# A change to a kernel

A Trainium2 kernel in raw Bass. Each change is traced through the code before it is run; then its result is given, and at the end why.

## The inputs

From the reference program:

~~~python
kernel_name = 'mk_xattn_ffn_d4_seqx_r8_1b00a1'
~~~

The reference program's inputs, by name, type and shape:

~~~text
x: float32 [32, 56, 128]
ctx_1024: float32 [32, 1500, 128]
mask_BxS2_ik0: int32 [32, 1500]
mask_BxS2_bk0: bool [32, 1500]
L0_xattn_Wq: float32 [128, 128]
L0_xattn_bq: float32 [128]
L0_xattn_Wk: float32 [128, 128]
L0_xattn_bk: float32 [128]
L0_ffn_gate_w: float32 [8, 128]
L0_ffn_gate_b: float32 [8]
L0_ffn_w1: float32 [8, 512, 128]
L0_ffn_b1: float32 [8, 512]
L0_ffn_w2: float32 [8, 128, 512]
L0_ffn_b2: float32 [8, 128]
L1_xattn_Wq: float32 [128, 128]
L1_xattn_bq: float32 [128]
L1_xattn_Wk: float32 [128, 128]
L1_xattn_bk: float32 [128]
L1_xattn_Wv: float32 [128, 128]
L1_xattn_bv: float32 [128]
L1_xattn_Wo: float32 [128, 128]
L1_xattn_bo: float32 [128]
L1_ffn_gate_w: float32 [128, 8]
L1_ffn_gate_b: float32 [8]
L1_ffn_w1: float32 [8, 128, 512]
L1_ffn_b1: float32 [8, 512]
L1_ffn_w2: float32 [8, 512, 128]
L1_ffn_b2: float32 [8, 128]
L2_xattn_w_q: float32 [128, 128]
L2_xattn_w_k: float32 [128, 128]
L2_xattn_w_v: float32 [128, 128]
L2_xattn_w_o: float32 [128, 128]
L2_ffn_w1: float32 [128, 512]
L2_ffn_b1: float32 [512]
L2_ffn_w2: float32 [512, 128]
L2_ffn_b2: float32 [128]
L3_xattn_ln_x_w: float32 [128]
L3_xattn_ln_x_b: float32 [128]
L3_xattn_ln_l_w: float32 [128]
L3_xattn_ln_l_b: float32 [128]
L3_xattn_Wq: float32 [128, 512]
L3_xattn_Wkv: float32 [128, 1024]
L3_xattn_q_scale: float32 [64]
L3_xattn_k_scale: float32 [64]
L3_xattn_Wo: float32 [512, 128]
L3_xattn_ln_o_w: float32 [128]
L3_xattn_ln_o_b: float32 [128]
L3_ffn_gate_w: float32 [2, 128]
L3_ffn_w1: float32 [2, 128, 512]
L3_ffn_b1: float32 [2, 512]
L3_ffn_w2: float32 [2, 512, 128]
L3_ffn_b2: float32 [2, 128]
L3_ffn_sw1: float32 [128, 512]
L3_ffn_sb1: float32 [512]
L3_ffn_sw2: float32 [512, 128]
L3_ffn_sb2: float32 [128]
~~~

## The kernel

This version passes the check below. Parts that the changes do not touch are left out, as marked.

~~~python
from contextlib import ExitStack
import concourse.bass as bass
from concourse import mybir
F32 = mybir.dt.float32
F32R = mybir.dt.float32r
I32 = mybir.dt.int32
ALU = mybir.AluOpType
ACT = mybir.ActivationFunctionType
AX = mybir.AxisListType
B, SQ, D = 32, 56, 128
SK = 1500
KT = 12
KP = SK // KT
TOK = B * SQ
NCH = 4
CH = TOK // NCH
NKC = 3
KC = SK // NKC
E, HID = 8, 512
# ... lines 20 to 22 left out
NG, HG = 2, 8
GF = HG * DK
GC = HG * SQ
HQ = H16 * SQ
RW = 2 * SQ
RT = HQ // RW
H8, DH = 8, 64
HQ3 = H8 * SQ
# ... lines 31 to 52 left out
def wait(eng, sem, value):
    if not isinstance(value, int) or value > 0:
        eng.wait_ge(sem, value)
# ... lines 56 to 63 left out
def clear(nc, sems):
    with nc.Block() as block:
        @block.gpsimd
        def _(pool):
            for sem in sems:
                pool.sem_clear(sem)
# ... lines 70 to 89 left out
def layer_norm(nc, s, name, src, dst, weight=None, bias=None, add_to=None):
# ... lines 91 to 95 left out
    def cols(t, c):
# ... lines 97 to 100 left out
        block = ctx.enter_context(nc.Block())
# ... lines 102 to 177 left out
def attention_one_head(nc, s, a):
    with ExitStack() as ctx:
        def sb(name, shape, dt=F32):
            return ctx.enter_context(nc.sbuf_tensor(f"a0_{name}", shape, dt))
        sems = []
        def sem(name):
            sems.append(ctx.enter_context(nc.semaphore(f"a0_{name}")))
            return sems[-1]
# ... lines 186 to 194 left out
        probs = [sb(f"probs{u}", [KP, KT, SQ]) for u in range(2)]
        prob_sum = sb("prob_sum", [KP, 2, SQ])
# ... lines 197 to 204 left out
        q_taken, rounded, rows_made, max_made, max_turned, shift_made = (
            sem(n) for n in ("q_taken", "rounded", "rows_made", "max_made", "max_turned", "shift_made"))
        scores_made, probs_made, summed, out_made, max_raised, inverted, scaled, added = (
# ... lines 208 to 210 left out
        block = batches.enter_context(nc.Block())
# ... lines 212 to 235 left out
        def _(pe):
# ... lines 237 to 250 left out
            def scores(b, u):
                wait(pe, probs_made, b - 1)
                for h in range(2):
                    for t in range(HALF):
                        nc.tensor.matmul(s.ps[0:KP, 3 + 2 * u + h, t * SQ:(t + 1) * SQ], ctx_T[u][:, h * HALF + t, :],
                                         q_b[u][:, :], start=(t == 0), stop=False, skip_group_check=True)
                pe.wait_ge(shift_made, b + 1)
                for h in range(2):
                    mm = nc.tensor.matmul(s.ps[0:KP, 3 + 2 * u + h, 0:HALF * SQ], s.ones[0:1, 0:KP],
                                          bcast(shift[:, u, :], HALF, 1), start=False, stop=True,
                                          skip_group_check=True)
                mm.then_inc(scores_made, 1)
# ... lines 263 to 296 left out
        def _(dve):
# ... lines 298 to 315 left out
            def sums(b, u):
                dve.wait_ge(probs_made, b + 1)
                wait(dve, out_made, b - 1)
                nc.vector.tensor_reduce(prob_sum[:, u, :], probs[u][:, :, :].rearrange("p t q -> p q t"), AX.X,
                                        ALU.add).then_inc(summed, 1)
            def outputs(b):
# ... lines 322 to 324 left out
                wait(dve, added, b)
                nc.vector.tensor_tensor(delta[:, :], s.ps[:, 7, 64:64 + SQ], inv[:, :], ALU.mult).then_inc(scaled, 1)
                dve.wait_ge(scaled, b + 1)
                nc.vector.tensor_tensor(s.x_T[:, batch_of(b)], s.x_T[:, batch_of(b)], delta[:, :], ALU.add)\
                    .then_inc(added, 1)
# ... lines 330 to 349 left out
        clear(nc, sems)
def mixture(nc, s, a, layer, norm, top2):
    with ExitStack() as ctx:
        def sb(name, shape, dt=F32):
            return ctx.enter_context(nc.sbuf_tensor(f"{layer}f_{name}", shape, dt))
        sems = []
        def sem(name):
            sems.append(ctx.enter_context(nc.semaphore(f"{layer}f_{name}")))
            return sems[-1]
        w1, w2 = sb("w1", [D, E * HID]), sb("w2", [D, E * HT * D])
        moe_loaded = sem("moe_loaded")
# ... lines 361 to 382 left out
        logits_made, gates_ready, step, exps_made, bias_made, rank_made = (
            sem(n) for n in ("logits_made", "gates_ready", "step", "exps_made", "bias_made", "rank_made"))
        with nc.Block() as block:
            @block.tensor
            def _(pe):
# ... lines 388 to 394 left out
                pe.wait_ge(bias_made, 2)
# ... lines 396 to 404 left out
            def _(act):
                if top2:
                    act.wait_ge(exps_made, 1)
                    nc.scalar.activation(best[:, :, :], best[:, :, :], ACT.Exp).then_inc(exps_made, 1)
            @block.gpsimd
            def _(pool):
                nc.gpsimd.memset(b1_blocks[:, :, :, :], 0.0).then_inc(bias_made, 1)
# ... lines 412 to 414 left out
            def _(dve):
# ... lines 416 to 420 left out
                dve.wait_ge(bias_made, 1)
                for e in range(E):
                    ins = nc.vector.tensor_copy(b1_blocks[:, e, :, e], b1[:, e, :])
                ins.then_inc(bias_made, 1)
# ... lines 425 to 436 left out
                if top2:
                    nc.vector.tensor_tensor(best[:, :, :], logits[:, :, :], bcast(row_max[:, :], E, 2), ALU.subtract)\
                        .then_inc(exps_made, 1)
                    chain(nc.vector.scalar_tensor_tensor(logits[:, :, :], won[:, :, :], -1e38, logits[:, :, :],
                                                         ALU.mult, ALU.add))
                    dve.wait_ge(exps_made, 2)
# ... lines 443 to 457 left out
        hidden_made, hidden_taken, out_made, out_taken, spread_made, spread_taken = (
            sem(n) for n in ("hidden_made", "hidden_taken", "out_made", "out_taken", "spread_made", "spread_taken"))
        start_at_one(nc, [spread_taken, hidden_taken, out_taken, out_made])
        NT = E * HT
        with nc.Block() as block:
            @block.tensor
            def _(pe):
                with pe.Fori(0, NCH) as c:
                    def spread_weights(e):
# ... lines 467 to 471 left out
                        mm.then_inc(spread_made, 1)
# ... lines 473 to 497 left out
            def _(act):
                with act.Fori(0, NCH) as c:
                    for e in range(E):
                        act.wait_ge(spread_made, c * E + e + 1)
# ... lines 502 to 508 left out
            def _(dve):
                with dve.Fori(0, NCH) as c:
                    for n in range(NT):
# ... lines 512 to 518 left out
                        nc.vector.scalar_tensor_tensor(hidden[:, n % 4, :], s.ps[:, n % 4, 0:CH],
                                                       neg_b1[:, e, n % HT:n % HT + 1], spread[:, e % 2, :],
                                                       ALU.max, ALU.mult).then_inc(hidden_taken, 1)
                    dve.wait_ge(out_made, 1 + c * NT + NT)
                    nc.vector.tensor_tensor(s.x_T[:, bass.ds(c * CH, CH)], s.x_T[:, bass.ds(c * CH, CH)],
                                            s.ps[:, 4, 0:CH], ALU.add).then_inc(out_taken, 1)
        clear(nc, sems)
def attention_16_heads(nc, s, a, layer, masked, biased):
    with ExitStack() as ctx:
        def sb(name, shape, dt=F32):
            return ctx.enter_context(nc.sbuf_tensor(f"{layer}a_{name}", shape, dt))
        def sem(name):
            return ctx.enter_context(nc.semaphore(f"{layer}a_{name}"))
        wq, wk = sb("wq", [D, NG, 2, GF]), sb("wk", [D, NG, 2, GF])
        wv = sb("wv", [D, D])
# ... lines 534 to 551 left out
        probs = [sb(f"probs{u}", [KP, HQ]) for u in range(2)]
# ... lines 553 to 560 left out
        prep_loaded, zeroed, cut, prep = sem("prep_loaded"), sem("zeroed"), sem("cut"), sem("prep")
        with nc.Block() as block:
# ... lines 563 to 580 left out
            def _(dve):
# ... lines 582 to 586 left out
                nc.vector.tensor_tensor(group_mask[:, :], head_mask[:, 0:HG], head_mask[:, HG:], ALU.add).then_inc(prep, 1)
                nc.vector.tensor_copy(sum_rows[:, :, :], bcast(s.ident[:, DK:D:32], 32, 2)).then_inc(prep, 1)
            @block.sync
            def _(sp):
# ... lines 591 to 594 left out
                sp.dma_start(wv[:, :], a[f"{layer}_WvT"]).then_inc(prep_loaded, 16)
# ... lines 596 to 619 left out
        loaded = [sem("even_loaded"), sem("odd_loaded")]
        (q_split, qd_made, masks_made, k_both_made, k_hi_made, k_lo_made, scratch_dve, scratch_act, k_rows,
         max_made, max_turned, max_split, row_moved, scores_made, probs_made, probs_used, acc_taken, sums_made,
         inverted, normed, products) = (
            sem(n) for n in ("q_split", "qd_made", "masks_made", "k_both_made", "k_hi_made", "k_lo_made", "scratch_dve", "scratch_act", "k_rows", "max_made", "max_turned", "max_split",
# ... lines 625 to 658 left out
        block = batches.enter_context(nc.Block())
        @block.sync
        def _(sp):
# ... lines 662 to 671 left out
            def move_rows(b, u):
                sp.wait_ge(max_split, b * 2 + 2)
                wait(sp, scores_made, b * KT - KT)
                for k, part in enumerate((max_hi, max_lo)):
                    for g in range(NG):
                        sp.dma_start(q_shift[g][u][GF + k:GF + k + 1, :].bitcast(F32),
                                     part[g * (RT // 2):(g + 1) * (RT // 2), u, :].bitcast(F32)).then_inc(row_moved, 16)
# ... lines 679 to 692 left out
        def _(pool):
            def take_queries(b, u, g):
                for n, (part, dst) in enumerate(((q[g], q_both[g][u][:, :]), (q_lo[g], q_shift[g][u][0:GF, :]))):
                    rows = dst.shape[0]
                    nc.gpsimd.tensor_tensor(dst.rearrange("p (h q) -> p h q", h=HG),
                                            bcast(part[:, batch_of(b)], HG, 1), bcast(group_mask[0:rows, :], SQ, 2),
                                            ALU.mult).then_inc(qd_made, 1)
                    pool.wait_ge(qd_made, b * 4 + 2 * g + n + 1)
            def take_keys_lo(b, u, n):
                pool.wait_ge(k_both_made, b * NK + n + 1)
                lo = k_both[n % 2][u][GF:, n // 2 * KC:(n // 2 + 1) * KC]
                nc.gpsimd.tensor_tensor(lo, k_full[n % 2][GF:, :], lo.bitcast(F32), ALU.subtract).then_inc(k_lo_made, 1)
# ... lines 705 to 716 left out
        def _(pe):
            def keys_product(b, u, i, n):
                if n == 0:
                    pe.wait_ge(loaded[u], i * (16 * NL) + 16 * NL)
                wait_for_bank(pe, b, ("keys", n))
                k = n // 2
                nc.tensor.matmul(s.ps[:, bank(("keys", n)), 0:KC], wk[:, n % 2].rearrange("i r f -> i (r f)"),
                                 ctx_T[u][:, :, :].rearrange("d t p -> d (t p)")[:, k * KC:(k + 1) * KC],
                                 start=True, stop=True).then_inc(products, 1)
# ... lines 726 to 741 left out
            def turn(b, u):
                pe.wait_ge(max_made, b + 1)
                wait(pe, normed, b - 2)
                nc.tensor.transpose(s.ps[0:RT, 7, 0:RW], max_col[:, u, :], s.ident[0:RW, 0:RW]).then_inc(max_turned, 1)
# ... lines 746 to 755 left out
            def spread_sums(b, split):
                pe.wait_ge(acc_taken, b * 4 + 4)
                pe.wait_ge(max_split, split)
                nc.tensor.matmul(s.ps[:, 7, 256:256 + 4 * SQ], sum_rows[:, :, :].rearrange("p j i -> p (j i)"),
                                 acc[:, :], start=True, stop=True).then_inc(sums_made, 1)
# ... lines 761 to 801 left out
        def _(act):
            def take_keys(b, u, n):
                act.wait_ge(scratch_dve, b * ND + emptied_by_dve(("keys", n)))
                wait(act, scores_made, b * KT - KT)
                cols = slice(n // 2 * KC, (n // 2 + 1) * KC)
                nc.scalar.activation(k_both[n % 2][u][:, cols], k_full[n % 2][:, :], ACT.Copy).then_inc(k_both_made, 1)
                nc.scalar.activation(k_hi[n % 2][u][0:GF, cols], k_full[n % 2][0:GF, :], ACT.Copy).then_inc(k_hi_made, 1)
# ... lines 809 to 841 left out
        def _(dve):
            for n in range(NG * NCH):
                g, c = n // NCH, n % NCH
                cols, rounded = slice(c * CH, (c + 1) * CH), q_both[c // 2][c % 2]
                if g:
                    dve.wait_ge(q_split, 2 * (n - NCH) + 2)
                nc.vector.tensor_copy(rounded[0:GF, :], q[g][0:GF, cols]).then_inc(q_split, 1)
# ... lines 849 to 851 left out
            def empty_keys(b, n):
                g, cols = n % 2, slice(n // 2 * KC, (n // 2 + 1) * KC)
# ... lines 854 to 857 left out
                if masked:
                    nc.vector.scalar_tensor_tensor(k_full[n % 2][:, :], product, bias_k[:, g:g + 1], valid_row[:, cols],
                                                   ALU.add, ALU.mult).then_inc(scratch_dve, 1)
# ... lines 861 to 863 left out
            def empty_rows(b, u, n):
                t, k, g = rows_of(n)
                scores, best = s.ps[0:RW, bank(("rows", n)), 0:KC], chunk_max[:, u, t, k:k + 1]
                dve.wait_ge(k_rows, b * ROWS + n + 1)
                if masked:
                    nc.vector.memset(carrier[:, n:n + 1], 0.0)
                    nc.vector.tensor_tensor_reduce(scores, scores, neg_row[0:RW, k * KC:(k + 1) * KC], 1.0, -3e38,
                                                   ALU.add, ALU.max, best).then_inc(scratch_dve, 1)
                else:
                    nc.vector.tensor_reduce(best, scores, AX.X, ALU.max).then_inc(scratch_dve, 1)
            def prepare(b, u, i):
# ... lines 875 to 891 left out
                nc.vector.tensor_reduce(max_col[:, u, :], chunk_max[:, u, :, :], AX.X, ALU.max, negate=True)\
                    .then_inc(max_made, 1)
            def split(b, u):
# ... lines 895 to 898 left out
                nc.vector.tensor_tensor(max_lo[:, u, :], s.ps[0:RT, 7, 0:RW], max_hi[:, u, :].bitcast(F32), ALU.subtract)\
                    .then_inc(max_split, 1)
            def norm(b):
                dve.wait_ge(sums_made, b + 1)
                nc.vector.reciprocal(inv[:, :], s.ps[:, 7, 256:256 + 4 * SQ]).then_inc(inverted, 1)
                dve.wait_ge(inverted, b + 1)
                nc.vector.tensor_tensor(heads_out[:, :, batch_of(b)], acc[:, :].rearrange("p (c q) -> p c q", c=4),
                                        inv[:, :].rearrange("p (c q) -> p c q", c=4), ALU.mult).then_inc(normed, 1)
# ... lines 907 to 915 left out
                norm(b - 1)
                norm(b)
            one_ahead(dve, first, step, end)
        batches.close()
        output_projection(nc, s, layer, heads_out, wo_quad, bv_quad, bias[:, 0:1])
def output_projection(nc, s, name, heads_out, wo_quad, bv_quad, bias):
    with ExitStack() as ctx:
        biased, product_made, added = (ctx.enter_context(nc.semaphore(f"{name}_{n}"))
                                       for n in ("biased", "product_made", "added"))
        block = ctx.enter_context(nc.Block())
        @block.tensor
        def _(pe):
            for c in range(NCH):
                pe.wait_ge(biased, c + 1)
                for g in range(4):
                    mm = nc.tensor.matmul(s.ps[:, c, 0:CH], wo_quad[:, g, :], heads_out[:, g, c * CH:(c + 1) * CH],
                                          start=(g == 0), stop=(g == 3))
                mm.then_inc(product_made, 1)
        @block.gpsimd
        def _(pool):
            for c in range(NCH):
                cols = heads_out[:, :, c * CH:(c + 1) * CH]
                nc.gpsimd.tensor_tensor(cols, cols, bcast(bv_quad[:, :], CH, 2), ALU.add).then_inc(biased, 1)
        @block.vector
        def _(dve):
            for c in range(NCH):
                dve.wait_ge(product_made, c + 1)
                nc.vector.scalar_tensor_tensor(s.x_T[:, c * CH:(c + 1) * CH], s.ps[:, c, 0:CH], bias,
                                               s.x_T[:, c * CH:(c + 1) * CH], ALU.add, ALU.add).then_inc(added, 1)
def quantized(nc, s, a):
    with ExitStack() as ctx:
        def sb(name, shape, dt=F32):
            return ctx.enter_context(nc.sbuf_tensor(f"q2_{name}", shape, dt))
        def sem(name):
            return ctx.enter_context(nc.semaphore(f"q2_{name}"))
        w1, w2, b1, b2 = sb("w1", [D, HID]), sb("w2", [D, HT, D]), sb("b1", [D, HT]), sb("b2", [D, 1])
        quarter = sb("quarter", [D, 1])
# ... lines 953 to 956 left out
        ready, hidden_made, scaled, step, cells, ends, sloped, out_made = (
            sem(n) for n in ("ready", "hidden_made", "scaled", "step", "cells", "ends", "sloped", "out_made"))
        start_at_one(nc, [scaled, step, out_made])
        STEPS = 12
        block = ctx.enter_context(nc.Block())
# ... lines 962 to 986 left out
        def _(pool):
            with pool.Fori(0, NCH) as c:
                pool.wait_ge(ends, c * 2 + 2)
                nc.gpsimd.tensor_tensor(y1[:, :, :], y1[:, :, :], y0[:, :, :], ALU.subtract).then_inc(sloped, 1)
                pool.wait_ge(sloped, c * 2 + 1)
                pool.wait_ge(step, 1 + c * STEPS + 5)
                nc.gpsimd.tensor_tensor(y1[:, :, :], y1[:, :, :], clamped[:, :, :], ALU.mult).then_inc(sloped, 1)
        @block.vector
        def _(dve):
            nc.vector.memset(quarter[:, :], 0.25).then_inc(ready, 1)
            nc.vector.tensor_scalar(b1[:, :], b1[:, :], 256.0, None, ALU.mult).then_inc(ready, 1)
            nc.vector.tensor_scalar(b2[:, :], b2[:, :], 256.0, None, ALU.mult).then_inc(ready, 1)
# ... lines 999 to 1023 left out
def routed(nc, s, a):
    NE = 3
    with ExitStack() as ctx:
        def sb(name, shape, dt=F32):
            return ctx.enter_context(nc.sbuf_tensor(f"r3_{name}", shape, dt))
        def sem(name):
            return ctx.enter_context(nc.semaphore(f"r3_{name}"))
# ... lines 1031 to 1040 left out
        ready, gates_made, second_taken, route, hidden_made, hidden_taken, out_made, out_taken = (
            sem(n) for n in ("ready", "gates_made", "second_taken", "route", "hidden_made", "hidden_taken",
# ... lines 1043 to 1045 left out
        block = ctx.enter_context(nc.Block())
# ... lines 1047 to 1091 left out
        def _(dve):
            nc.vector.tensor_copy(gates[:, :, :], bcast(gate[:, :], D, 2)).then_inc(ready, 1)
            nc.vector.tensor_reduce(bias[:, :], b2[:, :], AX.X, ALU.add).then_inc(ready, 1)
            dve.wait_ge(ready, 2)
            with dve.Fori(0, NCH) as c:
# ... lines 1097 to 1101 left out
                nc.vector.tensor_tensor(routed_x[:, 0, :], routed_x[:, 1, :], chunk, ALU.mult).then_inc(route, 1)
                dve.wait_ge(route, 1 + c * 3 + 2)
                nc.vector.tensor_tensor(routed_x[:, 1, :], chunk, routed_x[:, 0, :], ALU.subtract).then_inc(route, 1)
                dve.wait_ge(out_made, 1 + c * NT + NT)
                nc.vector.scalar_tensor_tensor(s.x_T[:, bass.ds(c * CH, CH)], s.ps[:, 4, 0:CH], bias[:, 0:1],
                                               s.x_T[:, bass.ds(c * CH, CH)], ALU.add, ALU.add).then_inc(out_taken, 1)
def attention_latents(nc, s, a):
    with ExitStack() as ctx:
        def sb(name, shape, dt=F32):
            return ctx.enter_context(nc.sbuf_tensor(f"l3_{name}", shape, dt))
        def sem(name):
            return ctx.enter_context(nc.semaphore(f"l3_{name}"))
        NP = 4
        affine = sb("affine", [D, 6])
        latents = sb("latents", [D, TOK])
# ... lines 1117 to 1122 stand in the diff
        load(nc, s, [(affine[:, k:k + 1], a[f"L3_{n}"]) for k, n in
                           enumerate(("ln_x_w", "ln_x_b", "ln_l_w", "ln_l_b", "ln_o_w", "ln_o_b"))] +
             [(wq[:, :], a["L3_Wq"]), (wk[:, :], a["L3_Wk"]), (wkT[:, :, :], a["L3_WkT"]), (wv[:, :], a["L3_Wv"]),
              (wo[:, :, :], a["L3_Wo"]), (bx_rows[:, :], a["L3_bx_row"].broadcast_to([SQ, D]))])
        layer_norm(nc, s, "l3l", s.xn, latents, affine[:, 2:3], affine[:, 3:4])
        with ExitStack() as sub:
            def tmp(name, shape, dt=F32):
                return sub.enter_context(nc.sbuf_tensor(f"l3_{name}", shape, dt))
            masks = tmp("masks", [KP, B, KT], mybir.dt.uint8)
            scales = tmp("scales", [D, 2])
            head_sel, head_selT = tmp("head_sel", [D, NP, H8]), tmp("head_selT", [H8, NP, D])
            squares = tmp("squares", [D, NP, CH])
            inv = tmp("q_inv", [H8, CH])
            load(nc, s, [(masks[:, :, :], a["mask_B"].rearrange("b (p t) -> p b t", t=KT)), (scales[0:DH, 0:1], a["L3_q_scale"]),
                                (scales[DH:D, 0:1], a["L3_q_scale"]), (scales[0:DH, 1:2], a["L3_k_scale"]),
                                (scales[DH:D, 1:2], a["L3_k_scale"])])
            made, step, q_made, squared, norms_made, std, spread_made = (
                sub.enter_context(nc.semaphore(f"l3q_{n}")) for n in
                ("made", "step", "q_made", "squared", "norms_made", "std", "spread_made"))
            with nc.Block() as block:
                @block.gpsimd
                def _(pool):
# ... lines 1145 to 1147 left out
                    nc.gpsimd.affine_select(out=head_sel[:, :, :], in_=head_sel[:, :, :], compare_op=ALU.is_ge, fill=0.0,
                                            base=0, pattern=[[D, NP], [-DH, H8]], channel_multiplier=1).then_inc(made, 1)
                    nc.gpsimd.affine_select(out=head_selT[:, :, :], in_=head_selT[:, :, :], compare_op=ALU.is_ge,
                                            fill=0.0, base=0, pattern=[[D, NP], [1, D]], channel_multiplier=-DH)\
# ... lines 1152 to 1156 left out
                    nc.gpsimd.affine_select(out=head_selT[:, :, :], in_=head_selT[:, :, :], compare_op=ALU.is_ge,
                                            fill=0.0, base=DH - 1, pattern=[[-D, NP], [-1, D]],
                                            channel_multiplier=DH).then_inc(made, 1)
                @block.tensor
                def _(pe):
                    pe.wait_ge(made, 6)
                    for c in range(NCH):
# ... lines 1164 to 1175 left out
                        for j in range(NP):
                            if j:
                                pe.wait_ge(q_made, 4 * c + j)
                            nc.tensor.matmul(s.ps[:, 5, 0:CH], head_selT[:, j, :], inv[:, :], start=True, stop=True)\
                                .then_inc(spread_made, 1)
                @block.scalar
                def _(act):
                    for c in range(NCH):
                        act.wait_ge(norms_made, 2 * c + 1)
                        nc.scalar.activation(squares[:, :, :], s.ps[:, 0:NP, 0:CH], ACT.Square).then_inc(squared, 1)
                        act.wait_ge(norms_made, 2 * c + 2)
                        if c:
                            act.wait_ge(spread_made, 4 * c)
                        nc.scalar.activation(inv[:, :], s.ps[0:H8, 4, 0:CH], ACT.Sqrt).then_inc(std, 1)
                @block.vector
                def _(dve):
                    nc.vector.tensor_scalar(neg_cols[:, :, :], masks[:, :, :], 0.0, NEVER, ALU.is_equal, ALU.mult)\
                        .then_inc(step, 1)
                    nc.vector.scalar_tensor_tensor(scales[:, 0:1], scales[:, 0:1], 8.0, scales[:, 1:2], ALU.mult,
                                                   ALU.mult).then_inc(step, 1)
                    for c in range(NCH):
# ... lines 1197 to 1200 left out
                        nc.vector.reciprocal(inv[:, :], inv[:, :]).then_inc(step, 1)
                        nc.vector.tensor_scalar(q[:, :, c * CH:(c + 1) * CH], s.ps[:, 0:NP, 0:CH], scales[:, 0:1],
                                                None, ALU.mult).then_inc(step, 1)
                        dve.wait_ge(step, 2 + 3 * c + 3)
                        for j in range(NP):
# ... lines 1206 to 1212 stand in the diff
                for j in range(NP):
# ... lines 1214 to 1219 stand in the diff
                                          stop=(j == NP - 1))
# ... lines 1221 to 1226 stand in the diff
                nc.vector.tensor_copy(out_bias[:, :], s.ps[:, 1, 0:1]).then_inc(bias_taken, 1)
        T = KT + 1
        NG = KT // 4
        raw = [sb(f"ctx_N{u}", [KP, KT, D]) for u in range(2)]
        z = [sb(f"z{u}", [KP, KT, D]) for u in range(2)]
        stats, moments, rstd = sb("stats", [KP, KT, 6]), sb("moments", [KP, 4, KT]), sb("rstd", [KP, KT])
        mean_rstd = sb("mean_rstd", [KP, KT])
        xnT = [sb(f"xnT{u}", [D, SK + SQ]) for u in range(2)]
        lat_N = [sb(f"lat_N{u}", [SQ, D]) for u in range(2)]
        squares = sb("k_squares", [KP, 2, HID])
        norms = sb("norms", [KP, KT + 1, H8])
        inv_norms = sb("inv_norms", [KP, KT + 1, H8])
        q_blocks = sb("q_blocks", [D, NP, 2, SQ])
        G = sb("G", [D, HQ3])
        neg = [sb(f"neg{u}", [KP, KT]) for u in range(2)]
        S = sb("S", [KP, KT + 1, HQ3])
        top = sb("top", [KP, HQ3])
# ... lines 1244 to 1262 stand in the diff
        def rows(t):
            return KP if t < KT else SQ
        batches = ExitStack()
        block = batches.enter_context(nc.Block())
        def staged(eng, first, step, last):
# ... lines 1268 to 1287 left out
        def _(pool):
            def queries(b):
                wait(pool, G_made, b)
                for half in range(2):
                    r = slice(half * DH, (half + 1) * DH)
                    nc.gpsimd.tensor_copy(q_blocks[r, :, half, :], q[r, :, batch_of(b)]).then_inc(qb_made, 1)
                    pool.wait_ge(qb_made, b * 2 + half + 1)
            def take_latents(b, u):
# ... lines 1296 to 1301 stand in the diff
                    r = rows(t)
                    nc.gpsimd.tensor_tensor(S[0:r, t, :], S[0:r, t, :], shift[0:r, :], ALU.add).then_inc(shifted, 1)
            def first():
                nc.gpsimd.memset(q_blocks[:, :, :, :], 0.0).then_inc(blocks_zeroed, 1)
                pool.wait_ge(blocks_zeroed, 1)
# ... lines 1307 to 1314 stand in the diff
                    queries(b + 2)
            def last(b, u, i):
                subtract_maxima(b)
            staged(pool, first, step, last)
        @block.tensor
        def _(pe):
            def turn_context(b, u, g):
# ... lines 1322 to 1327 left out
                if g < NG:
                    for t in range(4):
                        mm = nc.tensor.transpose(s.ps[:, g % 2, t * KP:(t + 1) * KP], z[u][:, 4 * g + t, :],
                                                 s.ident[0:KP, 0:KP])
                    mm.then_inc(turned, 1)
                else:
                    nc.tensor.transpose(s.ps[0:SQ, NG % 2, 0:D], xnT[u][:, SK:], s.ident[:, :]).then_inc(lat_turned, 1)
# ... lines 1335 to 1337 left out
            def key_product(b, u, t):
# ... lines 1339 to 1344 left out
                nc.tensor.matmul(s.ps[0:rows(t), t % 2, 0:HID], xnT[u][:, t * KP:t * KP + rows(t)], wk[:, :],
                                 start=True, stop=True).then_inc(k_made, 1)
            def queries_through_keys(b):
                pe.wait_ge(qb_made, b * 2 + 2)
                wait(pe, maxed, b)
                for j in range(NP):
                    mm = nc.tensor.matmul(s.ps[:, 4, j * 2 * SQ:(j + 1) * 2 * SQ], wkT[:, j, :],
                                          q_blocks[:, j, :, :].rearrange("p h q -> p (h q)"), start=True, stop=True,
                                          skip_group_check=True)
                mm.then_inc(G_made, 1)
            def score_product(b, u, t):
# ... lines 1356 to 1358 left out
                nc.tensor.matmul(s.ps[0:rows(t), 2 + t % 2, 0:HQ3], xnT[u][:, t * KP:t * KP + rows(t)], G[:, :],
                                 start=True, stop=True).then_inc(raw_made, 1)
            def turn_maxima(b):
                pe.wait_ge(topped, b * KT + KT)
                wait(pe, y_taken, b)
                for j in range(NP):
                    mm = nc.tensor.transpose(s.ps[0:2 * SQ, 4, j * KP:(j + 1) * KP], top[:, j * 2 * SQ:(j + 1) * 2 * SQ],
                                             s.ident[0:KP, 0:KP])
                mm.then_inc(top_turned, 1)
            def spread_maxima(b):
                pe.wait_ge(diag_made, b + 1)
# ... lines 1370 to 1400 stand in the diff
                for j in range(NP):
                    mm = nc.tensor.matmul(s.ps[:, 4, 0:SQ], wo[:, j, :], heads[:, j, :], start=(j == 0), stop=(j == NP - 1))
                mm.then_inc(y_made, 1)
            def scores(b, u, more, between):
                for t in range(T):
                    if more and t == T - 1:
                        latents_may_turn(b + 1)
                    score_product(b, u, t)
                    if t in between:
                        between[t]()
                    if more and t >= T - 1 - NG:
                        turn_context(b + 1, 1 - u, t - (T - 1 - NG))
            def first():
# ... lines 1414 to 1421 left out
                scores(0, 0, True, {})
            def step(b, u, i, more):
# ... lines 1424 to 1427 left out
                        spread_maxima(b)
                    if t == 4:
                        queries_through_keys(b + 1)
                    if t >= AHEAD:
                        weigh(b, u, t - AHEAD)
# ... lines 1433 to 1445 stand in the diff
        @block.scalar
        def _(act):
            def std(b):
                act.wait_ge(stats_made, b * (KT + NM) + KT + NM)
                wait(act, z_made, b)
                nc.scalar.activation(rstd[:, :], moments[:, 3, :], ACT.Sqrt, bias=s.eps[0:KP, 0:1], scale=1.0 / D)\
# ... lines 1452 to 1458 stand in the diff
                ins.then_inc(z_made, 1)
            def take_context(b, u):
                wait(act, raw_made, b * T - T)
                for g in range(NG):
                    act.wait_ge(turned, b * NG + g + 1)
                    nc.scalar.activation(xnT[u][:, g * 4 * KP:(g + 1) * 4 * KP], s.ps[:, g % 2, 0:4 * KP], ACT.Identity,
                                         bias=affine[:, 1:2], scale=affine[:, 0:1]).then_inc(xnT_made, 1)
            def square(b, t):
                act.wait_ge(k_made, b * T + t + 1)
                wait(act, reduced, b * T + t - 1)
                nc.scalar.activation(squares[0:rows(t), t % 2, :], s.ps[0:rows(t), t % 2, 0:HID], ACT.Square)\
                    .then_inc(squared, 1)
            def take_queries(b):
                act.wait_ge(G_made, b + 1)
                wait(act, raw_made, b * T)
                nc.scalar.activation(G[:, :], s.ps[:, 4, 0:HQ3], ACT.Copy).then_inc(G_taken, 1)
            def root(b):
                act.wait_ge(reduced, b * T + T)
                nc.scalar.activation(inv_norms[:, :, :], norms[:, :, :], ACT.Sqrt).then_inc(root_made, 1)
            def take_shift(b):
                act.wait_ge(spread_made, b + 1)
                nc.scalar.activation(shift[:, :], s.ps[0:KP, 5, 0:HQ3], ACT.Copy).then_inc(shift_made, 1)
            def exp(b, t):
# ... lines 1482 to 1489 stand in the diff
                normalize(0, 0)
                std(1)
                normalize(1, 1)
                take_context(0, 0)
                for t in range(T):
# ... lines 1495 to 1498 left out
            def step(b, u, i, more):
# ... lines 1500 to 1504 left out
                if more:
# ... lines 1506 to 1508 left out
                if more:
# ... lines 1510 to 1518 left out
        def _(dve):
# ... lines 1520 to 1523 left out
            def moments_of(b):
                dve.wait_ge(stats_made, b * (KT + NM) + KT)
                wait(dve, z_made, b)
                nc.vector.tensor_tensor(moments[:, 0, :], stats[:, :, 1], stats[:, :, 4], ALU.add).then_inc(stats_made, 1)
                nc.vector.tensor_tensor(moments[:, 1, :], stats[:, :, 1], stats[:, :, 4], ALU.subtract).then_inc(stats_made, 1)
                nc.vector.tensor_tensor(moments[:, 2, :], stats[:, :, 2], stats[:, :, 5], ALU.add).then_inc(stats_made, 1)
                dve.wait_ge(stats_made, b * (KT + NM) + KT + 3)
                nc.vector.tensor_scalar(moments[:, 0, :], moments[:, 0, :], 0.5, None, ALU.mult).then_inc(mean_made, 1)
                nc.vector.tensor_tensor(moments[:, 1, :], moments[:, 1, :], moments[:, 1, :], ALU.mult).then_inc(mean_made, 1)
                dve.wait_ge(mean_made, b * 2 + 2)
                nc.vector.scalar_tensor_tensor(moments[:, 3, :], moments[:, 1, :], D / 4.0, moments[:, 2, :], ALU.mult,
                                               ALU.add).then_inc(stats_made, 1)
# ... lines 1536 to 1545 left out
            def reduce_squares(b, t):
# ... lines 1547 to 1550 left out
                nc.vector.tensor_reduce(norms[0:r, t, :], squares[0:r, t % 2, :].rearrange("p (h d) -> p h d", h=H8),
                                        AX.X, ALU.add).then_inc(reduced, 1)
# ... lines 1553 to 1558 left out
            def scale_scores(b, u, t):
# ... lines 1560 to 1563 left out
                heads_of = (S[0:r, t, :].rearrange("p (h q) -> p h q", h=H8),
                            s.ps[0:r, 2 + t % 2, 0:HQ3].rearrange("p (h q) -> p h q", h=H8))
                factors = bcast(inv_norms[0:r, t, :], SQ, 2)
                if t < KT:
                    ins = nc.vector.scalar_tensor_tensor(*heads_of, neg[u][:, t:t + 1], factors, ALU.add, ALU.mult)
                else:
                    ins = nc.vector.tensor_tensor(*heads_of, factors, ALU.mult)
                ins.then_inc(S_made, 1)
            def raise_top(b, t):
# ... lines 1573 to 1575 left out
                nc.vector.tensor_tensor(top[0:r, :], S[0:r, 0, :] if t == 1 else top[0:r, :], S[0:r, t, :], ALU.max)\
                    .then_inc(topped, 1)
            def scores(b, u, between):
                for t in range(T):
                    scale_scores(b, u, t)
                    if t >= 2:
                        raise_top(b, t - 1)
                    if t in between:
                        between[t]()
                raise_top(b, KT)
            def maxima(b):
                dve.wait_ge(top_turned, b + 1)
                nc.vector.tensor_reduce(neg_max[:, :], s.ps[0:2 * SQ, 4, 0:NP * KP].rearrange("p (j k) -> p j k", j=NP),
                                        AX.X, ALU.max, negate=True).then_inc(maxed, 1)
# ... lines 1590 to 1610 stand in the diff
                nc.vector.tensor_tensor(heads[:, :, :].rearrange("p j q -> p (j q)"), s.ps[:, 5, 256:256 + NP * SQ],
                                        inv[:, :], ALU.mult).then_inc(heads_taken, 1)
            def take_output(b):
                dve.wait_ge(y_made, b + 1)
                nc.vector.tensor_scalar(latents[:, batch_of(b)], s.ps[:, 4, 0:SQ], out_bias[:, 0:1], None, ALU.add)\
                    .then_inc(y_taken, 1)
            def first():
                nc.vector.memset(norms[:, :, :], 1.0).then_inc(init, 1)
                dve.wait_ge(init, 1)
                for t in range(KT):
# ... lines 1621 to 1633 left out
                scores(0, 0, {})
                center_latents(1, 1)
            def step(b, u, i, more):
                maxima(b)
                for t in range(T):
# ... lines 1639 to 1662 stand in the diff
        batches.close()
        layer_norm(nc, s, "l3o", latents, s.xn, affine[:, 4:5], affine[:, 5:6], add_to=s.x_T)
def build(nc, a, out_T):
    with ExitStack() as ctx:
        def sb(name, shape, dt=F32):
            return ctx.enter_context(nc.sbuf_tensor(name, shape, dt))
        def sem(name):
            return ctx.enter_context(nc.semaphore(name))
        s = Shared()
        s.ps = ctx.enter_context(nc.psum_tensor("ps", [D, 8, 512], F32))
        s.x_T, s.xn, s.ident, s.ones = sb("x_T", [D, TOK]), sb("xn", [D, TOK]), sb("ident", [D, D]), sb("ones", [D, D])
        s.average, s.eps = sb("average", [D, D]), sb("eps", [D, 1])
        s.means_made, s.centred, s.squared, s.vars_made, s.std_made, s.inverted, s.spread_made, s.scaled = (
            sem(n) for n in ("means_made", "centred", "squared", "vars_made", "std_made", "inverted", "spread_made",
                             "scaled"))
        s.product_made, s.product_taken, s.loaded, s.x_loaded, s.zeroed, s.consts_made = (
            sem(n) for n in ("product_made", "product_taken", "loaded", "x_loaded", "zeroed", "consts_made"))
        stored = sem("stored")
# ... lines 1681 to 1759 left out
~~~

## The check

Each version is built for the chip and then run in the instruction-level simulator with its race detector on. The run must end, and the outputs must be finite and agree with the reference within bounds. A version can fail by a data race, a semaphore race, a deadlock, NaN or inf, wrong values, a read of memory that it has not written, or a refusal by the build. The simulator fills memory that was never written with NaN and refuses most reads of bytes that still belong to an earlier tile.

## Change 1, to the kernel above

~~~diff
--- before.py
+++ after.py
@@ -1117,6 +1117,7 @@
         q = sb("q", [D, NP, TOK])
         wq, wk, wkT, wv = sb("wq", [D, HID]), sb("wk", [D, HID]), sb("wkT", [D, NP, D]), sb("wv", [D, HID])
         wo = sb("wo", [D, NP, D])
+        fold, wv_z = sb("fold", [D, D]), sb("wv_z", [D, HID])
         bx_rows = sb("bx_rows", [SQ, D])
         values_bias, out_bias = sb("values_bias", [D, NP]), sb("out_bias", [D, 1])
         neg_cols = sb("neg_cols", [KP, B, KT])
@@ -1206,7 +1207,7 @@
                             dve.wait_ge(spread_made, 4 * c + j + 1)
                             cols = q[:, j, c * CH:(c + 1) * CH]
                             nc.vector.tensor_tensor(cols, cols, s.ps[:, 5, 0:CH], ALU.mult).then_inc(q_made, 1)
-        bias_made, bias_taken = sem("bias_made"), sem("bias_taken")
+        bias_made, bias_taken, folded = sem("bias_made"), sem("bias_taken"), sem("folded")
         with nc.Block() as block:
             @block.tensor
             def _(pe):
@@ -1214,6 +1215,8 @@
                     mm = nc.tensor.matmul(s.ps[:, 0, j:j + 1], wv[:, j * D:(j + 1) * D], affine[:, 1:2], start=True,
                                           stop=True, skip_group_check=True)
                 mm.then_inc(bias_made, 1)
+                pe.wait_ge(folded, 1)
+                nc.tensor.matmul(s.ps[:, 2, :], fold[:, :], wv[:, :], start=True, stop=True).then_inc(folded, 1)
                 pe.wait_ge(bias_taken, 1)
                 for j in range(NP):
                     mm = nc.tensor.matmul(s.ps[:, 1, 0:1], wo[:, j, :], values_bias[:, j:j + 1], start=(j == 0),
@@ -1221,6 +1224,10 @@
                 mm.then_inc(bias_made, 1)
             @block.vector
             def _(dve):
+                nc.vector.tensor_scalar(fold[:, :], s.ident[:, :], s.ident[:, D - 1:D], affine[:, 0:1], ALU.subtract,
+                                        ALU.mult).then_inc(folded, 1)
+                dve.wait_ge(folded, 2)
+                nc.vector.tensor_copy(wv_z[:, :], s.ps[:, 2, :]).then_inc(folded, 1)
                 dve.wait_ge(bias_made, 1)
                 nc.vector.tensor_copy(values_bias[:, :], s.ps[:, 0, 0:NP]).then_inc(bias_taken, 1)
                 dve.wait_ge(bias_made, 2)
@@ -1244,19 +1251,18 @@
         neg_max = sb("neg_max", [2 * SQ, NP])
         diag = sb("diag", [2 * SQ, NP, 2 * SQ])
         shift = sb("shift", [KP, HQ3])
-        prob_sum = sb("prob_sum", [KP, NG, HQ3])
         inv, mixed, mixed_lat = sb("inv", [D, NP * SQ]), sb("mixed", [D, HQ3]), sb("mixed_lat", [D, HQ3])
         heads = sb("heads", [D, NP, SQ])
         loaded = [sem("even_loaded"), sem("odd_loaded")]
         (init, blocks_zeroed, lat_copied, qb_made, stats_made, mean_made, std_made, rstd_made, z_made, turned,
          xnT_made, lat_turned, lat_made, k_made, squared, reduced, root_made, inv_made, G_made, G_taken, negs_made,
          raw_made, S_made, topped, top_turned, maxed, diag_made, spread_made, shift_made, shifted, exps_made,
-         summed, sums_made, lat_mixed, mixed_made, inv_sums, heads_made, heads_taken, y_made, y_taken) = (
+         ones_made, weighed, lat_weighed, sums_made, lat_mixed, mixed_made, inv_sums, heads_made, heads_taken, y_made, y_taken) = (
             sem(n) for n in (
                 "init", "blocks_zeroed", "lat_copied", "qb_made", "stats_made", "mean_made", "std_made", "rstd_made",
                 "z_made", "turned", "xnT_made", "lat_turned", "lat_made", "k_made", "squared", "reduced", "root_made",
                 "inv_made", "G_made", "G_taken", "negs_made", "raw_made", "S_made", "topped", "top_turned", "maxed",
-                "diag_made", "spread_made", "shift_made", "shifted", "exps_made", "summed", "sums_made", "lat_mixed", "mixed_made",
+                "diag_made", "spread_made", "shift_made", "shifted", "exps_made", "ones_made", "weighed", "lat_weighed", "sums_made", "lat_mixed", "mixed_made",
                 "inv_sums", "heads_made", "heads_taken", "y_made", "y_taken"))
         NM = 4
         AHEAD = 5
@@ -1296,6 +1302,9 @@
                 wait(pool, raw_made, b * T - T)
                 nc.gpsimd.tensor_copy(xnT[u][:, SK:], latents[:, batch_of(b)]).then_inc(lat_copied, 1)
                 pool.wait_ge(lat_copied, b + 1)
+            def place_ones(b, u):
+                pool.wait_ge(turned, b * NG + NG)
+                nc.gpsimd.memset(z[u][:, :, D - 1:D], 1.0).then_inc(ones_made, 1)
             def subtract_maxima(b):
                 pool.wait_ge(shift_made, b + 1)
                 for t in range(T):
@@ -1307,8 +1316,10 @@
                 take_latents(0, 0)
                 queries(0)
                 take_latents(1, 1)
+                place_ones(0, 0)
                 queries(1)
             def step(b, u, i, more):
+                place_ones(b + 1, 1 - u)
                 subtract_maxima(b)
                 if more:
                     take_latents(b + 2, u)
@@ -1370,31 +1381,35 @@
                 wait(pe, heads_taken, b)
                 nc.tensor.matmul(s.ps[0:KP, 5, 0:HQ3], s.ones[0:2 * SQ, 0:KP], diag[:, :, :].rearrange("p j q -> p (j q)"),
                                  start=True, stop=True).then_inc(spread_made, 1)
-            def half_sums(keys, probs, start, stop):
+            def half_sums(rows_of_ones, probs, start, stop):
                 for half in range(2):
                     mm = nc.tensor.matmul(s.ps[half * DH:(half + 1) * DH, 5, 0:NP * SQ].rearrange("p (j q) -> p j q", j=NP),
-                                          s.ones[0:keys, 0:DH],
+                                          rows_of_ones,
                                           probs.rearrange("p (j h q) -> p h j q", j=NP, h=2)[:, half],
                                           start=start, stop=stop, skip_group_check=True)
                 return mm
             def weigh(b, u, t):
                 pe.wait_ge(exps_made, b * T + t + 1)
-                nc.tensor.matmul(s.ps[:, 6, 0:HQ3], z[u][:, t, :], S[:, t, :], start=(t == 0), stop=(t == KT - 1))
+                if t == 0:
+                    pe.wait_ge(ones_made, b + 1)
+                mm = nc.tensor.matmul(s.ps[:, 6, 0:HQ3], z[u][:, t, :], S[:, t, :], start=(t == 0), stop=(t == KT - 1))
+                if t == KT - 1:
+                    mm.then_inc(weighed, 1)
             def weigh_latents(b, u):
                 pe.wait_ge(exps_made, b * T + T)
                 nc.tensor.matmul(s.ps[:, 7, 0:HQ3], lat_N[u][:, :], S[0:SQ, KT, :], start=True, stop=True)
-                half_sums(SQ, S[0:SQ, KT, :], True, False)
-                for g in range(NG):
-                    pe.wait_ge(summed, b * NG + g + 1)
-                    mm = half_sums(KP, prob_sum[:, g, :], False, g == NG - 1)
-                mm.then_inc(sums_made, 1)
+                half_sums(s.ones[0:SQ, 0:DH], S[0:SQ, KT, :], True, False).then_inc(lat_weighed, 1)
+            def context_sums(b):
+                pe.wait_ge(mixed_made, b + 1)
+                half_sums(s.ident[:, D - 1:D].broadcast_to([D, DH]), mixed[:, :], False, True).then_inc(sums_made, 1)
             def value_product(b):
-                pe.wait_ge(mixed_made, b + 1)
+                pe.wait_ge(lat_mixed, b + 1)
                 for h in range(H8):
                     r = slice((h % 2) * DH, (h % 2 + 1) * DH)
                     cols = slice(256 + (h // 2) * SQ, 256 + (h // 2 + 1) * SQ)
-                    mm = nc.tensor.matmul(s.ps[r, 5, cols], wv[:, h * DH:(h + 1) * DH], mixed[:, h * SQ:(h + 1) * SQ],
-                                          start=True, stop=True, skip_group_check=True)
+                    for w, part, of_z in ((wv_z, mixed, True), (wv, mixed_lat, False)):
+                        mm = nc.tensor.matmul(s.ps[r, 5, cols], w[:, h * DH:(h + 1) * DH], part[:, h * SQ:(h + 1) * SQ],
+                                              start=of_z, stop=not of_z, skip_group_check=True)
                 mm.then_inc(heads_made, 1)
             def project_out(b):
                 pe.wait_ge(heads_taken, b + 1)
@@ -1433,13 +1448,15 @@
                 for t in range(T - AHEAD, KT):
                     weigh(b, u, t)
                 weigh_latents(b, u)
-                scores(b + 1, 1 - u, more, {2: lambda: value_product(b), 7: lambda: project_out(b)})
+                scores(b + 1, 1 - u, more, {1: lambda: context_sums(b), 3: lambda: value_product(b),
+                                             8: lambda: project_out(b)})
             def last(b, u, i):
                 turn_maxima(b)
                 spread_maxima(b)
                 for t in range(KT):
                     weigh(b, u, t)
                 weigh_latents(b, u)
+                context_sums(b)
                 value_product(b)
                 project_out(b)
             staged(pe, first, step, last)
@@ -1452,7 +1469,7 @@
                     .then_inc(std_made, 1)
             def normalize(b, u):
                 act.wait_ge(rstd_made, b * 2 + 2)
-                wait(act, sums_made, b - 1)
+                wait(act, weighed, b - 1)
                 for t in range(KT):
                     ins = nc.scalar.activation(z[u][:, t, :], raw[u][:, t, :], ACT.Identity, bias=mean_rstd[:, t:t + 1],
                                                scale=rstd[:, t:t + 1])
@@ -1482,8 +1499,8 @@
                 act.wait_ge(shifted, b * T + t + 1)
                 nc.scalar.activation(S[0:rows(t), t, :], S[0:rows(t), t, :], ACT.Exp).then_inc(exps_made, 1)
             def take_latents_sum(b):
-                act.wait_ge(sums_made, b + 1)
-                wait(act, mixed_made, b)
+                act.wait_ge(lat_weighed, b + 1)
+                wait(act, heads_made, b)
                 nc.scalar.activation(mixed_lat[:, :], s.ps[:, 7, 0:HQ3], ACT.Copy).then_inc(lat_mixed, 1)
             def first():
                 std(0)
@@ -1590,21 +1607,19 @@
                 dve.wait_ge(maxed, b + 1)
                 nc.vector.tensor_tensor(diag[:, :, :], bcast(s.ident[0:2 * SQ, 0:2 * SQ], NP, 1),
                                         bcast(neg_max[:, :], 2 * SQ, 2), ALU.mult).then_inc(diag_made, 1)
-            def sum_probs(b, g):
-                dve.wait_ge(exps_made, b * T + 4 * g + 4)
-                nc.vector.tensor_reduce(prob_sum[:, g, :], S[:, 4 * g:4 * g + 4, :].rearrange("p t c -> p c t"), AX.X,
-                                        ALU.add).then_inc(summed, 1)
             def center_latents(b, u):
                 dve.wait_ge(lat_turned, b + 1)
-                wait(dve, sums_made, b - 1)
+                wait(dve, lat_weighed, b - 1)
                 nc.vector.tensor_tensor(lat_N[u][:, :], s.ps[0:SQ, NG % 2, 0:D], bx_rows[:, :], ALU.subtract)\
                     .then_inc(lat_made, 1)
             def mix(b):
+                dve.wait_ge(weighed, b + 1)
+                wait(dve, heads_made, b)
+                nc.vector.tensor_copy(mixed[:, :], s.ps[:, 6, 0:HQ3]).then_inc(mixed_made, 1)
+            def invert_sums(b):
                 dve.wait_ge(sums_made, b + 1)
+                wait(dve, heads_taken, b)
                 nc.vector.reciprocal(inv[:, :], s.ps[:, 5, 0:NP * SQ]).then_inc(inv_sums, 1)
-                dve.wait_ge(lat_mixed, b + 1)
-                nc.vector.scalar_tensor_tensor(mixed[:, :], s.ps[:, 6, 0:HQ3], affine[:, 0:1], mixed_lat[:, :],
-                                               ALU.mult, ALU.add).then_inc(mixed_made, 1)
             def take_heads(b):
                 dve.wait_ge(inv_sums, b + 1)
                 dve.wait_ge(heads_made, b + 1)
@@ -1639,24 +1654,21 @@
                     reduce_squares(b + 1, t)
                     if more and t < KT:
                         take_stats(b + 2, u, t, i * 16 + 32)
-                    if t % 4 == 2 and t > 4:
-                        sum_probs(b, t // 4 - 1)
                 if more:
                     moments_of(b + 2)
-                sum_probs(b, NG - 1)
                 invert_norms(b + 1)
                 if more:
                     take_negs(b + 2, u)
                     invert_std(b + 2)
                 mix(b)
-                scores(b + 1, 1 - u, {3: lambda: take_heads(b), 9: lambda: take_output(b)})
+                scores(b + 1, 1 - u, {2: lambda: invert_sums(b), 4: lambda: take_heads(b),
+                                             10: lambda: take_output(b)})
                 if more:
                     center_latents(b + 2, u)
             def last(b, u, i):
                 maxima(b)
-                for g in range(NG):
-                    sum_probs(b, g)
                 mix(b)
+                invert_sums(b)
                 take_heads(b)
                 take_output(b)
             staged(dve, first, step, last)
~~~

### Trace

1. Hunks in order.
- Adds SBUF `fold` [128,128] and `wv_z` [128,512].
- Adds `folded`. PE multiplies `fold` by `wv` into bank 2. DVE builds `fold` and copies bank 2 to `wv_z`.
- Drops `prob_sum` and `summed`. Adds `ones_made`, `weighed`, `lat_weighed`.
- Pool gains `place_ones`, writing column 127 of `z[u]`.
- `half_sums` takes its stationary operand as an argument. Latent sums and context sums are split, both in bank 5 columns 0:224. `value_product` becomes two matmuls per head in bank 5 columns 256:480, and waits on `lat_mixed`.
- PE slots in `scores` become 1, 3, 8.
- ACT: `normalize` waits on `weighed`. `take_latents_sum` waits on `lat_weighed` and `heads_made`.
- DVE: `sum_probs` goes, `mix` becomes a plain copy of bank 6, and `invert_sums` is a separate call at slot 2. `take_heads` moves to 4 and `take_output` to 10.

2. Is the fold algebra right? `fold[k,m] = (ident[k,m] - ident[k,127]) * gamma[k]`. The matmul gives `wv_z[m,n] = gamma[m]*wv[m,n] - gamma[127]*wv[127,n]`, and row 127 is zero. A normalized row of `z` sums to zero over its 128 features, so `z[127]` is minus the sum of the others and the missing term is restored. With column 127 set to 1, `mixed[127,:]` is the sum of the probabilities, and it meets a zero row in `wv_z`. The values agree.

3. Are the new operands legal? The two pointer scalars, `s.ident[:, D - 1:D]` and `affine[:, 0:1]`, are both fp32, and two scalars in one instruction must have the same dtype. The output `s.ps[:, 2, :]` is 512 fp32 columns, exactly one bank. The Pool memset touches only SBUF. The stationary `s.ident[:, D - 1:D].broadcast_to([D, DH])` is [128,64] with step 0, and it selects row 127 of `mixed`. Contraction is over 128 rows on both sides.

4. The `folded` chain: DVE raises it to 1, PE waits for 1 and raises it to 2, DVE waits for 2 and raises it to 3. Each wait has a single possible supplier. PE's `bias_made` increment precedes its wait and DVE's first instruction waits on nothing, so no cycle forms. `wv_z` is written in a block before the batches.

5. Could `place_ones` overwrite `z` before the transposes read it? For b=0 it waits for `turned` 3, after all three groups of batch 0. In step b it handles b+1 and waits for (b+2)*3, which the preceding `scores` on PE has issued. For b=0 PE reaches `weigh(0,0,0)` with `ones_made >= 1`. The last step supplies the ones for the final batch. `normalize(b+2)` waits for `weighed >= b+1`, and that PE work already waited on `ones_made`, so the rewrite of `z[u]` is ordered. In `first`, `place_ones(0, 0)` needs only transposes, which need no later Pool work. It closes.

6. SBUF reuse. `mixed` is rewritten after `heads_made >= b`, and `mixed_lat` likewise. `inv` is rewritten after `heads_taken >= b`. `lat_N[u]` for batch b waits for `lat_weighed >= b-1`. For `S`, DVE passes `weighed >= b+1` in `mix(b)` before `scores(b + 1)`, which covers tiles 0 to 11. Tile 12 is read by the latent matmuls, and `invert_sums(b)` at slot 2 waits for `sums_made`, later on PE, before tile 12 is rewritten. The removed `sum_probs` readers need no wait.

7. Does the bank 5 accumulation survive its split? Latent sums use start=True on both partition halves and set bits in columns 0:224. Score products at t=0 and 1 write banks 2 and 3. `context_sums` then uses start=False and accumulates. `value_product`, whose start=True clears the bank's bits, comes later at slot 3. Within each head, z has start=True and the latent part start=False before the next head starts, so no half-finished group is cleared. Values hold.

8. Banks 6 and 7. DVE reads bank 6 in `mix`; `context_sums` waits for `mixed_made`, ahead of the next batch's `weigh`. ACT reads bank 7 and raises `lat_mixed`; `value_product` waits for it before the next `weigh_latents`. Both are ordered.

9. Bank 5 readers. The old `mix` did the reciprocal of `s.ps[:, 5, 0:NP * SQ]`, then the instruction raising `mixed_made`. The old `value_product` began with `pe.wait_ge(mixed_made, b + 1)`, which put it behind the reciprocal through DVE's in-order queue. Now `mixed_made` is raised before the reciprocal, and the reciprocal stands in `invert_sums`, raising `inv_sums`. Which PE wait covers `inv_sums` before `value_product`? Its only new wait is `pe.wait_ge(lat_mixed, b + 1)`, fed by ACT after `lat_weighed` and the previous `heads_made`. Neither depends on `invert_sums(b)`.

10. Follow `last`. PE issues `context_sums(b)`; its completion raises `sums_made` to b+1. DVE, waiting in `invert_sums`, starts reading bank 5 columns 0:224 on all 128 partitions. PE goes straight on to `value_product(b)`. `lat_mixed` needed only the earlier `lat_weighed`, so it can already be there, and sixteen matmuls write bank 5 columns 256:480 in the same four quadrants. The bytes are disjoint, but the bank and quadrants coincide. The Trainium skill's page "PSUM — Partial Sum Buffer" says that a TensorE write and a VectorE read in one bank and quadrant at once collide even at disjoint columns, and that guards must go by bank and quadrant.

11. Does a steady step hide it? PE reaches `value_product` after issuing score product 3. DVE does `invert_sums` after scaling tile 2 and raising the top with tile 1. Even if product 3 needs tile 1's `S_made` for its bank (those wait lines are left out), that orders nothing after tile 2. `heads_taken` guards only the next `spread_maxima`. So the pair is unordered there too. Elsewhere the kernel guards this shape explicitly: `spread_sums` waits on `max_split` although bank 7 columns 0:112 and 256:480 are disjoint.

12. Deadlock check at the new slots. DVE slot 2 needs PE slot 1, DVE slot 4 needs PE slot 3, and DVE slot 10 needs PE slot 8. PE slot 8 needs `heads_taken` from DVE slot 4. The printed waits form no cycle. SBUF growth is 2,560 bytes against 5,376 removed.

13. Weighing: algebra, bits, ones placement and buffer reuse hold. The fault is the lost order between DVE's reciprocal on bank 5 and PE's value products into bank 5. It stands in every batch, and in `last` the two start almost together. The expected report is a PSUM bank conflict, a data race. The remaining doubt is whether the detector reports disjoint columns of one bank.

Verdict before the run: it fails with a data race (chance of passing: 12 in 100).

### Result

The version failed with a data race.

~~~text
PsumBankConflict: PSUM bank conflict (core 0): DVE READ(ps) and the earlier PE WRITE(ps) both use PSUM bank 5, partitions 0-31, and nothing orders them: the earlier instruction is PE instruction #20445 and engine DVE is only synchronized with PE instructions through #20435.
Prior Instruction I-12826 :  PE Matmult out=[dt.float32@ps_set+2928:[[4096, 64], [1, 56]]] in=[dt.float32@l3_mixed_set+224:[[448, 128], [1, 56]], dt.float32@l3_wv_z_set+256:[[512, 128], [1, 64]]] start_tensor_calc=True stop_tensor_calc=False tile_size=(128, 64) tile_position=(0, 0) 
Current Instruction I-14583 : DVE Reciprocal wait:S[l3_sums_made]>=1 out=[dt.float32@l3_inv_set:[[224, 128], [1, 224]]] in=[dt.float32@ps_set+2560:[[4096, 128], [1, 224]]]  update:S[l3_inv_sums]++1
~~~

## Trying a fix

Steps 9 to 11 found it. PE #20445 is a `value_product` matmul (`mixed`, `wv_z`, bank 5); the DVE reader is `invert_sums`, ordered with PE only through #20435. `value_product` must wait for `inv_sums`; a wait on DVE's side would leave the next PE write unheld.

~~~diff
--- before.py
+++ after.py
@@ -1405,4 +1405,5 @@
             def value_product(b):
                 pe.wait_ge(lat_mixed, b + 1)
+                pe.wait_ge(inv_sums, b + 1)
                 for h in range(H8):
                     r = slice((h % 2) * DH, (h % 2 + 1) * DH)
~~~

The wait puts all sixteen value products behind the reciprocal of the same batch, in `step` and in `last`. DVE slot 2 needs only `sums_made` from PE slot 1, the earlier `heads_taken` and products 0 to 2, all issued before PE slot 3, so the printed waits close no cycle. Later batches were not reached before the stop, and left-out waits at the moved slots could still hide a second fault; that risk looks small. Chance of passing: 87 in 100.

The patched version stopped with an error in the simulator.

~~~text
RuntimeError: Attempt to update semaphore #174 r3_out_taken but uncleared and last updated by L1_product_made
~~~

### A second try, on top of the first

The bank 5 fault is gone: the run now stops in `r3_out_taken`, a semaphore of `routed`. The first patch adds no semaphore, so the new fault was hidden. Semaphore #174 served as `L1_product_made`, which `output_projection` hands back without a clear, unlike `attention_one_head` and `mixture`. Change 1 adds `folded` and replaces `summed` by `ones_made`, `weighed` and `lat_weighed`: three more. Allocation likely goes through fresh and cleared numbers first, so three more push `routed` onto an uncleared one. The count must fall by three, which restores the passing kernel's allocation and touches no other layer. `bias_made` and `bias_taken` can carry the fold, `blocks_zeroed` the ones, and `weighed` both PE marks of a batch, 2b+1 and 2b+2.

~~~diff
--- before.py
+++ after.py
@@ -1208,5 +1208,5 @@
                             cols = q[:, j, c * CH:(c + 1) * CH]
                             nc.vector.tensor_tensor(cols, cols, s.ps[:, 5, 0:CH], ALU.mult).then_inc(q_made, 1)
-        bias_made, bias_taken, folded = sem("bias_made"), sem("bias_taken"), sem("folded")
+        bias_made, bias_taken = sem("bias_made"), sem("bias_taken")
         with nc.Block() as block:
             @block.tensor
@@ -1216,7 +1216,7 @@
                                           stop=True, skip_group_check=True)
                 mm.then_inc(bias_made, 1)
-                pe.wait_ge(folded, 1)
-                nc.tensor.matmul(s.ps[:, 2, :], fold[:, :], wv[:, :], start=True, stop=True).then_inc(folded, 1)
                 pe.wait_ge(bias_taken, 1)
+                nc.tensor.matmul(s.ps[:, 2, :], fold[:, :], wv[:, :], start=True, stop=True).then_inc(bias_made, 1)
+                pe.wait_ge(bias_taken, 3)
                 for j in range(NP):
                     mm = nc.tensor.matmul(s.ps[:, 1, 0:1], wo[:, j, :], values_bias[:, j:j + 1], start=(j == 0),
@@ -1226,10 +1226,9 @@
             def _(dve):
                 nc.vector.tensor_scalar(fold[:, :], s.ident[:, :], s.ident[:, D - 1:D], affine[:, 0:1], ALU.subtract,
-                                        ALU.mult).then_inc(folded, 1)
-                dve.wait_ge(folded, 2)
-                nc.vector.tensor_copy(wv_z[:, :], s.ps[:, 2, :]).then_inc(folded, 1)
-                dve.wait_ge(bias_made, 1)
+                                        ALU.mult).then_inc(bias_taken, 1)
+                dve.wait_ge(bias_made, 2)
+                nc.vector.tensor_copy(wv_z[:, :], s.ps[:, 2, :]).then_inc(bias_taken, 1)
                 nc.vector.tensor_copy(values_bias[:, :], s.ps[:, 0, 0:NP]).then_inc(bias_taken, 1)
-                dve.wait_ge(bias_made, 2)
+                dve.wait_ge(bias_made, 3)
                 nc.vector.tensor_copy(out_bias[:, :], s.ps[:, 1, 0:1]).then_inc(bias_taken, 1)
         T = KT + 1
@@ -1258,10 +1257,10 @@
          xnT_made, lat_turned, lat_made, k_made, squared, reduced, root_made, inv_made, G_made, G_taken, negs_made,
          raw_made, S_made, topped, top_turned, maxed, diag_made, spread_made, shift_made, shifted, exps_made,
-         ones_made, weighed, lat_weighed, sums_made, lat_mixed, mixed_made, inv_sums, heads_made, heads_taken, y_made, y_taken) = (
+         weighed, sums_made, lat_mixed, mixed_made, inv_sums, heads_made, heads_taken, y_made, y_taken) = (
             sem(n) for n in (
                 "init", "blocks_zeroed", "lat_copied", "qb_made", "stats_made", "mean_made", "std_made", "rstd_made",
                 "z_made", "turned", "xnT_made", "lat_turned", "lat_made", "k_made", "squared", "reduced", "root_made",
                 "inv_made", "G_made", "G_taken", "negs_made", "raw_made", "S_made", "topped", "top_turned", "maxed",
-                "diag_made", "spread_made", "shift_made", "shifted", "exps_made", "ones_made", "weighed", "lat_weighed", "sums_made", "lat_mixed", "mixed_made",
+                "diag_made", "spread_made", "shift_made", "shifted", "exps_made", "weighed", "sums_made", "lat_mixed", "mixed_made",
                 "inv_sums", "heads_made", "heads_taken", "y_made", "y_taken"))
         NM = 4
@@ -1305,5 +1304,5 @@
             def place_ones(b, u):
                 pool.wait_ge(turned, b * NG + NG)
-                nc.gpsimd.memset(z[u][:, :, D - 1:D], 1.0).then_inc(ones_made, 1)
+                nc.gpsimd.memset(z[u][:, :, D - 1:D], 1.0).then_inc(blocks_zeroed, 1)
             def subtract_maxima(b):
                 pool.wait_ge(shift_made, b + 1)
@@ -1392,5 +1391,5 @@
                 pe.wait_ge(exps_made, b * T + t + 1)
                 if t == 0:
-                    pe.wait_ge(ones_made, b + 1)
+                    pe.wait_ge(blocks_zeroed, b + 2)
                 mm = nc.tensor.matmul(s.ps[:, 6, 0:HQ3], z[u][:, t, :], S[:, t, :], start=(t == 0), stop=(t == KT - 1))
                 if t == KT - 1:
@@ -1399,5 +1398,5 @@
                 pe.wait_ge(exps_made, b * T + T)
                 nc.tensor.matmul(s.ps[:, 7, 0:HQ3], lat_N[u][:, :], S[0:SQ, KT, :], start=True, stop=True)
-                half_sums(s.ones[0:SQ, 0:DH], S[0:SQ, KT, :], True, False).then_inc(lat_weighed, 1)
+                half_sums(s.ones[0:SQ, 0:DH], S[0:SQ, KT, :], True, False).then_inc(weighed, 1)
             def context_sums(b):
                 pe.wait_ge(mixed_made, b + 1)
@@ -1471,5 +1470,5 @@
             def normalize(b, u):
                 act.wait_ge(rstd_made, b * 2 + 2)
-                wait(act, weighed, b - 1)
+                wait(act, weighed, b * 2 - 2)
                 for t in range(KT):
                     ins = nc.scalar.activation(z[u][:, t, :], raw[u][:, t, :], ACT.Identity, bias=mean_rstd[:, t:t + 1],
@@ -1501,5 +1500,5 @@
                 nc.scalar.activation(S[0:rows(t), t, :], S[0:rows(t), t, :], ACT.Exp).then_inc(exps_made, 1)
             def take_latents_sum(b):
-                act.wait_ge(lat_weighed, b + 1)
+                act.wait_ge(weighed, b * 2 + 2)
                 wait(act, heads_made, b)
                 nc.scalar.activation(mixed_lat[:, :], s.ps[:, 7, 0:HQ3], ACT.Copy).then_inc(lat_mixed, 1)
@@ -1611,9 +1610,9 @@
             def center_latents(b, u):
                 dve.wait_ge(lat_turned, b + 1)
-                wait(dve, lat_weighed, b - 1)
+                wait(dve, weighed, b * 2 - 2)
                 nc.vector.tensor_tensor(lat_N[u][:, :], s.ps[0:SQ, NG % 2, 0:D], bx_rows[:, :], ALU.subtract)\
                     .then_inc(lat_made, 1)
             def mix(b):
-                dve.wait_ge(weighed, b + 1)
+                dve.wait_ge(weighed, b * 2 + 1)
                 wait(dve, heads_made, b)
                 nc.vector.tensor_copy(mixed[:, :], s.ps[:, 6, 0:HQ3]).then_inc(mixed_made, 1)
~~~

The semaphore count returns to that of the passing kernel, so `routed` should draw the numbers it drew there. The merged counts stay ordered: each increment that a wait does not count follows the counted ones on its engine or follows the wait itself. Risks are a left-out use of `blocks_zeroed`, a miscount in the doubled `weighed`, and values that the earlier stops left unchecked; the counts recomputed from the printed lines agree. Chance of passing: 88 in 100.

The patched version passed the check.

The run confirms that the race and the semaphore refusal are gone; it was not run on a chip. For the race this is a cure. It gives up the overlap of reciprocal and head products, and `normalize` now also waits for the latent products. False: "unheld", since `spread_maxima` waits on `heads_taken`. Unproven: "must fall by three". The allocation order was guessed. The second fault is avoided, not removed: `output_projection` still clears nothing, so a later change that adds semaphores may meet it again.

## Why change 1 failed

The rule comes from the Trainium skill's PSUM page: guard by bank and quadrant, not by address. Before the change, `mix` issued the reciprocal ahead of the instruction raising `mixed_made`, for which `value_product` waited. By that page an overlap on a chip raises `PSUM_COLLISION` and can corrupt the read, so a run on a chip could end with that error and wrong values (none was made).

The second fault has its own rule, which rests on the refusal itself: a semaphore handed back raised and without a clear may not be updated under another name. `attention_one_head` and `mixture` keep to it by ending in `clear(nc, sems)`.

The trace in hindsight. The forecast of a data race was right. Step 9 decided it, by asking what now covers the reciprocal before `value_product`; step 10 applied the bank and quadrant rule. Step 11 covers the reported site: b = 0 likely lies in a steady step, while step 10 followed `last`. Step 11 allowed for left-out wait lines in `score_product`; the report, by which nothing orders the pair, bears it out. Its "guards only" is too strong, since `project_out` and `invert_sums` also wait on `heads_taken`, but neither wait orders this pair. The result settles the doubt in step 13: the detector does report disjoint columns of one bank.

The trace missed the second fault. Step 1 listed the new semaphores and step 12 counted SBUF bytes, but no step counted semaphores. The patched version keeps the two products per head in bank 5 and adds the wait on `inv_sums`.

To carry over. When a PSUM read is moved behind the semaphore increment that used to follow it, recheck every writer of that bank and quadrant that relied on that semaphore, disjoint columns included. Count the semaphores that a change adds, as well as the bytes: a later layer may be given one that nobody cleared.
